# Two attention blocks with feed-forward, then a top-2 routed expert layer

A Trainium2 kernel in raw Bass, and a series of changes to it. Each change is traced through the code, then its result is given.

The 32 sequences are taken as 16 pairs, and `in_turns` runs a software pipeline in which turn n handles pair n - k for each stage, with turns 5 to 14 in a hardware loop. PE, DVE, Activation, Pool and SP each run their own stream, and semaphores that count finished pairs or chunks order them. PSUM banks are shared in time: in the passing kernel `b_y` holds in turn `p_rT`, `p_att`, `p_lg`, `p_vp`, `p_ranks` and `p_y`, while `b_qk` holds the queries and keys. The first attention adds queries to keys on the DVE, applies `tanh` on Activation and reduces on the PE in eight chunks per pair through a ring of four buffers. After the loop, tokens sorted by expert are gathered tile by tile, run through the expert layers, and combined into the output.

## The inputs

The reference program's inputs, by name, type and shape:

~~~text
x: int32 [32, 96]
L0_tok_emb: float32 [8000, 128]
L0_tok_Wq: float32 [128, 128]
L0_tok_bq: float32 [128]
L0_tok_Wk: float32 [128, 128]
L0_tok_bk: float32 [128]
L0_tok_Wv: float32 [128, 128]
L0_tok_bv: float32 [128]
L0_tok_attn_scale: float32 [128]
L0_tok_Wo: float32 [128, 128]
L0_tok_bo: float32 [128]
L0_tok_g1: float32 [128]
L0_tok_beta1: float32 [128]
L0_tok_W1: float32 [128, 512]
L0_tok_bf1: float32 [512]
L0_tok_W2: float32 [512, 128]
L0_tok_bf2: float32 [128]
L0_tok_g2: float32 [128]
L0_tok_beta2: float32 [128]
L0_attn_Wq: float32 [1024, 128]
L0_attn_Wk: float32 [1024, 128]
L0_attn_Wv: float32 [1024, 128]
L0_attn_Wo: float32 [128, 1024]
L0_ffn_ln1_g: float32 [128]
L0_ffn_ln1_b: float32 [128]
L0_ffn_Wr: float32 [128, 64]
L0_ffn_codebook: float32 [64, 64]
L0_ffn_W1: float32 [64, 128, 512]
L0_ffn_b1: float32 [64, 512]
L0_ffn_W2: float32 [64, 512, 128]
L0_ffn_b2: float32 [64, 128]
L0_ffn_Ws1: float32 [128, 256]
L0_ffn_bs1: float32 [256]
L0_ffn_Ws2: float32 [256, 128]
L0_ffn_bs2: float32 [128]
L0_ffn_ffln_g: float32 [128]
L0_ffn_ffln_b: float32 [128]
L0_ffn_Wf1: float32 [128, 512]
L0_ffn_bf1: float32 [512]
L0_ffn_Wf2: float32 [512, 128]
L0_ffn_bf2: float32 [128]
~~~

## The kernel

This version passes the check below. Parts that the changes do not touch are left out, as marked.

~~~python
from contextlib import ExitStack
import concourse.bass as bass
import numpy as np
from concourse import mybir
F32 = mybir.dt.float32
I32 = mybir.dt.int32
U32 = mybir.dt.uint32
ACT = mybir.ActivationFunctionType
ALU = mybir.AluOpType
AX = mybir.AxisListType
B, N, D = 32, 96, 128
G = 2
PAIRS = B // G
TN = G * N
T = B * N
VOCAB, DFF, H = 8000, 512, 8
FC = DFF // D
E, DR, TOPK, DSH = 64, 64, 2, 256
SC2 = DSH // D
TILE = 128
RING = 4
MAXT = -(-((T * TOPK - E) // TILE + E) // RING) * RING
RESULT_LOADS = ((0, 1), (1, 2), (2, PAIRS))
TABN = E * T
QG = 4
SPLIT = 2
QM = N // (QG * SPLIT)
CQ = 3
CPB = QM // CQ
CH = G * CPB
CW = SPLIT * QG * CQ * N
TRING = 4
DEPTH = 5
VC = D + 2
EPS_TOK, EPS = 1e-6, 1e-5
SCALE = 1.0 / float(D) ** 0.5
TEMP = 0.7
SHARED = 0.25
MASKED = 1.0e30
DVE_LINKS = 14
WCOLS = 2 * DFF + FC
ROWS = ["bo", "g2", "beta2", "bs2", "fbf2"]
def known(value):
    return isinstance(value, int)
def wait(eng, sem, value, most=None):
    if known(value):
        if most is not None:
            value = min(value, most)
        if value <= 0:
            return
    eng.wait_ge(sem, value)
def in_turns(eng, body, loop=None):
    first, past = DEPTH, PAIRS - 1
    for n in range(-1, first):
        body(n)
    if loop is not None:
        loop.enter(first)
    with eng.Fori(first, past) as n:
        if loop is not None:
            loop.at(n)
        body(n)
    if loop is not None:
        loop.leave(past)
    for n in range(past, PAIRS + DEPTH):
        body(n)
def at(n, k, stage, *which):
    p = n - k
    if not known(p) or 0 <= p < PAIRS:
        stage(p, *which)
def program(nc, io, out):
    with ExitStack() as ctx:
        def sb(name, shape, dt=F32):
            return ctx.enter_context(nc.sbuf_tensor(name, shape, dt))
        def ps(name):
            return ctx.enter_context(nc.psum_tensor(name, [128, 512], F32))
        tok_dram = nc.dram_tensor("tok_dram", (TOPK * T, D), F32).ap()
        tab_dram = nc.dram_tensor("tab_dram", (TABN, 1), I32).ap()
        eo_dram = nc.dram_tensor("eo_dram", (TOPK * T, D), F32).ap()
# ... lines 79 to 99 left out
        vo = sb("vo", [D, H * D])
        wr = sb("wr", [D, DR])
        cbT = sb("cbT", [DR, E])
        ws1 = sb("ws1", [D, DSH])
        ws2 = sb("ws2", [D, SC2, D])
        wf1 = sb("wf1", [D, DFF])
        wf2 = sb("wf2", [D, FC, D])
        cols = sb("cols", [D, 11 + FC + SC2 + FC])
        bq, bk, ascale = cols[:, 0:1], cols[:, 1:2], cols[:, 2:3]
        ln1_g, ln1_b, ffln_g, ffln_b = (cols[:, i:i + 1] for i in range(3, 7))
        bv, g1, beta1, bf2 = (cols[:, i:i + 1] for i in range(7, 11))
# ... lines 111 to 115 left out
        bs2q = sb("bs2q", [N, D])
        tok_i = sb("tok_i", [N, B], I32)
        tok_f = sb("tok_f", [N, B])
        neg_f = sb("neg_f", [N, B])
        eidx = sb("eidx", [N, B], I32)
        choice = sb("choice", [N, B * TOPK], I32)
        res = sb("res", [N, PAIRS, G, D])
        hall = sb("hall", [D, PAIRS, TN])
        gaps = sb("gaps", [N, PAIRS * G])
        gap_e = sb("gap_e", [N, PAIRS * G])
        wts = sb("wts", [N, PAIRS, G * TOPK])
        tid_now = sb("tid_now", [N, G * TOPK], I32)
        slot_now = sb("slot_now", [N, G * TOPK], I32)
        hm = sb("hm", [N, G, D])
        xs = sb("xs", [N, G, D])
        xT = sb("xT", [D, TN])
        qT = sb("qT", [D, TN])
        bqk = sb("bqk", [D, 1])
        vrow = sb("vrow", [N, G, VC])
        nmax = sb("nmax", [128, SPLIT])
        rsum = sb("rsum", [N, G])
        p1 = sb("p1", [128, SPLIT, N])
        p1T = sb("p1T", [N, G, N])
        x1 = sb("x1", [N, G, D])
        x1h = sb("x1h", [N, G, D])
        x1T = sb("x1T", [D, TN])
        hid = sb("hid", [D, FC, TN])
        xg = sb("xg", [N, G, D])
        h0 = sb("h0", [N, G, D])
        xa = sb("xa", [N, G, D])
        xaT = sb("xaT", [D, TN])
        gT = sb("gT", [D, H, TN])
        vv = sb("vv", [N, G, H * D])
        pr_all = sb("pr", [128, G * H, N])
        pr = pr_all[0:N, :, :]
# ... lines 151 to 156 left out
        tn = sb("tn", [N, G, D])
        rT = sb("rT", [DR, TN])
        top = sb("top", [N, G, 8])
        topi = sb("topi", [N, G, 8], U32)
# ... lines 161 to 167 left out
        slotf = sb("slotf", [N, G * TOPK])
        stat = {n: sb("stat_" + n, [N, G, 6]) for n in ("x1", "x2", "h0", "h1")}
        mv = {n: sb("mv_" + n, [N, G, 2]) for n in ("x1", "x2", "h0", "h1")}
        rstd = {n: sb("rstd_" + n, [N, G]) for n in ("x1", "x2", "h0")}
        ve = {n: sb("ve_" + n, [N, G]) for n in ("x1", "x2", "h0")}
        ve_h = sb("ve_h", [N, 2 * G])
        rstd_h = sb("rstd_h", [N, 2 * G])
# ... lines 175 to 191 left out
        iscatter = sb("iscatter", [TILE, RING], I32)
        hrow = [sb(f"hrow{r}", [TILE, D]) for r in range(RING)]
        hbT = sb("hbT", [D, 2, TILE])
        act_h = sb("act_h", [D, 2, DFF])
        eo = [sb(f"eo{r}", [TILE, D]) for r in range(RING)]
        tbuf = sb("tbuf", [D, 2, CW])
        ring = [tbuf[:, 0, :], tbuf[:, 1, :], spread[:, 4 * H * D:4 * H * D + CW],
                wbuf[:, :, :].rearrange("p a n -> p (a n)")[:, 0:CW]]
        er = spread[0:N, :].rearrange("p (a g k d) -> p a g k d", a=PAIRS, g=G, k=TOPK)
        wl = sb("wl", [N, G * TOPK])
        sh = sb("sh", [D, SC2, TN])
        of = sb("of", [N, G, D])
        hm1, hm2, rh, rh2, fn, fT, fh = x1, xs, x1h, xg, xa, xT, hid
        fstat, fmv, fve, frstd = stat["x1"], mv["x1"], ve["x1"], rstd["x1"]
        b_s, b_qk, b_o, b_t, b_y = ps("b_s"), ps("b_qk"), ps("b_o"), ps("b_t"), ps("b_y")
        big = [ps("big0"), ps("big1"), ps("big2")]
        p_score = b_s[:, 0:SPLIT * N].rearrange("p (s n) -> p s n", s=SPLIT)
        p_k = b_qk[:, TN:2 * TN]
        p_vp = b_y[0:N, 0:G * D].rearrange("p (g n) -> p g n", g=G)
        p_rT = b_y[0:DR, 0:TN]
        p_lg = b_y[0:N, 288:288 + G * E].rearrange("p (g e) -> p g e", g=G)
        p_att = b_y[0:N, 0:G * VC].rearrange("p (g n) -> p g n", g=G)
        p_y = b_y[0:N, 0:G * D].rearrange("p (g n) -> p g n", g=G)
        p_ranks = b_y[0:N, 320:320 + G * E]
        p_rank = p_ranks.rearrange("p (g n) -> p g n", g=G)
        p_o = b_o[0:N, 0:G * D].rearrange("p (g n) -> p g n", g=G)
        s = {n: ctx.enter_context(nc.semaphore("s_" + n)) for n in [
            "ids", "ld_a", "ld_b", "late", "consts", "gate", "pool_c", "tab_init", "setup_mm", "setup",
            "raw_mm", "raw_ev", "emb0", "emb1", "emb2", "xs", "kept", "xs_t", "xT", "qk", "qk_ev", "add", "tanh", "score",
            "nmax", "exp1", "p1t", "p1T", "vp", "vp_ev", "att", "x1", "x1h", "x1_t", "x1T", "x1bT", "f", "f_ev", "y2",
            "x2", "h0_rows", "xa", "xa_t", "xaT", "hg", "hg_ev", "hv", "hv_ev", "s2", "s2_ev", "exp2", "rs2", "pn",
            "t2", "t2_ev", "o_init", "o", "h1n", "res", "tn", "tn_t", "hT", "r", "rT", "lg", "routed", "gap",
            "oh", "rank_ps", "rank", "slot", "tid", "scat", "tn_st", "gap_e", "wts", "chain",
            *[f"{m}_{n}" for m in ("var", "rstd") for n in ("x1", "x2", "h0", "h1")],
            "cnt", "tinfo", "trow", "ttab", "idrows", "idf", "ids_t", "iall", "cg", "cs",
            *[f"{n}{r}" for n in ("w", "h", "st") for r in range(RING)],
            "tr", "hbT", "g1", "silu", "g2", "eo",
            *[f"er{i}" for i in range(len(RESULT_LOADS))], "sh_ps", "sh", "ys", "fve", "frstd", "fn", "fT_ps",
            "fT", "f1", "fa", "f2", "of", "out"]}
        s_w, s_h, s_st = ([s[f"{n}{r}"] for r in range(RING)] for n in ("w", "h", "st"))
        BANK_S = [big[1], big[0], big[2], big[0]]
        BANK_T = [big[1], big[2], big[0], big[2]]
        BANK_G = [big[0], big[1], big[2], big[0]]
        BANK_V = [big[1], big[2], big[0], big[1]]
        block = ctx.enter_context(nc.Block())
        def gate(eng, sem, value):
            eng.wait_ge(sem, value)
            eng.sem_inc(s["gate"], 1)
        def turns_less(eng, n):
            at = MAXT + n
            return eng.value_load(ttab[0:1, at:at + 1], min_val=T * TOPK // TILE // RING - n,
                                  max_val=MAXT // RING - n)
        def pair_of(t, p):
            return t[:, bass.ds(p, 1), :, :].rearrange("p a g d -> p (a g) d")
        @block.sync
        def _(sp):
            def load(dst, src, sem):
                sp.dma_start(dst, src).then_inc(sem, 16)
# ... lines 250 to 274 left out
            def store_tokens(p):
                gate(sp, s["tn"], p + 1)
                rows = tok_dram[bass.ds(p * TN * TOPK, TN * TOPK), :]
                for k in range(TOPK):
                    sp.dma_start(rows.rearrange("(g n k) d -> n g k d", g=G, k=TOPK)[:, :, k, :],
                                 tn[:, :, :]).then_inc(s["tn_st"], 16)
# ... lines 281 to 304 left out
            def store_out(p):
                gate(sp, s["of"], p + 1)
                sp.dma_start(out[bass.ds(p * G, G), :, :].rearrange("g n d -> n g d"),
                             of[:, :, :]).then_inc(s["out"], 16)
# ... lines 309 to 314 left out
        def _(pool):
# ... lines 316 to 341 left out
            def keep_x(p):
                pool.wait_ge(s["xs"], p + 1)
                pool.tensor_copy(pair_of(res, p), xs[:, :, :]).then_inc(s["kept"], 1)
            def root(p, n):
                pool.wait_ge(s["var_" + n], p + 1)
                pool.tensor_tensor(rstd[n][:, :], ve[n][:, :], neghalf[:, 0:G], ALU.pow)\
                    .then_inc(s["rstd_" + n], 1)
            def roots_h1(p):
                pool.wait_ge(s["var_h1"], p + 1)
                pool.tensor_tensor(rstd_h[:, :], ve_h[:, :], neghalf[:, :], ALU.pow).then_inc(s["rstd_h1"], 1)
            def normalise(p, k):
                pool.wait_ge(s["rs2"], 4 * p + k + 1)
                v = pr[:, 4 * k:4 * k + 4, :]
                pool.tensor_tensor(v, v, rs2[:, 4 * k:4 * k + 4].unsqueeze(2).to_broadcast([N, 4, N]),
                                   ALU.mult).then_inc(s["pn"], 1)
            def take_ids(p):
                if known(p) and p == 0:
                    pool.wait_ge(s["tab_init"], 16)
# ... lines 360 to 363 left out
                gate(pool, s["tid"], p + 1)
            def scatter_ids(p, g):
                for k in range(TOPK):
                    j = g * TOPK + k
                    pool.indirect_dma_start(
                        tab_dram, bass.IndirectOffsetOnAxis(ap=slot_now[:, j:j + 1].bitcast(U32), axis=0),
                        tid_now[:, j:j + 1], None, bounds_check=TABN - 1,
                        oob_is_err=False).then_inc(s["scat"], 16)
            def body(n):
                at(n, 2, root, "x2")
                at(n, 3, normalise, 1)
                at(n, 2, root, "h0")
                at(n, 3, normalise, 2)
                at(n, 3, normalise, 3)
                at(n, 5, scatter_ids, 1)
                at(n, 1, root, "x1")
                at(n, -1, keep_x)
                at(n, 3, roots_h1)
                at(n, 2, normalise, 0)
                at(n, 4, take_ids)
                at(n, 4, scatter_ids, 0)
            in_turns(pool, body)
            pool.wait_ge(s["scat"], 16 * TOPK * B)
            pool.wait_ge(s["tinfo"], 1)
            pool.indirect_dma_start(
                idrows[:, :], None, tab_dram.rearrange("(a b) n -> a (b n)", b=TILE),
                bass.IndirectOffsetOnAxis(ap=trow[:, :].bitcast(U32), axis=0),
                bounds_check=TABN // TILE - 1, oob_is_err=False).then_inc(s["idrows"], 16)
            pool.wait_ge(s["ttab"], 1)
            turns = turns_less(pool, 0)
            pool.wait_ge(s["tn_st"], 16 * TOPK * PAIRS)
            def gather_tile(u, r, again=True):
                t = u * RING + r
                gate(pool, s["cg"], t + 1)
                if again:
                    gate(pool, s["tr"], t - RING + 1)
                pool.indirect_dma_start(
                    hrow[r][:, :], None, tok_dram,
# ... lines 402 to 437 left out
            def rstd_last(p):
                pool.wait_ge(s["fve"], p + 1)
                pool.tensor_tensor(frstd[:, :], fve[:, :], neghalf[:, 0:G], ALU.pow).then_inc(s["frstd"], 1)
# ... lines 441 to 444 left out
        def _(act):
            act.preload_act_table(ACT.Exp)
            def tanh(p, c):
                act.wait_ge(s["add"], p * CH + c + 1)
                v = ring[c % TRING]
                act.activation(v, v, ACT.Tanh).then_inc(s["tanh"], 1)
            def xT_copy(p):
                act.wait_ge(s["xs_t"], p + 1)
                act.activation(xT[:, :], b_t[:, 0:TN], ACT.Identity).then_inc(s["xT"], 1)
            def exp1(p):
                act.wait_ge(s["nmax"], p + 1)
                for x in range(SPLIT):
                    last = act.activation(p1[:, x, :], p_score[:, x, :], ACT.Exp, bias=nmax[:, x:x + 1])
                last.then_inc(s["exp1"], 1)
            def x1T_affine(p):
                act.wait_ge(s["x1_t"], p + 1)
                act.activation(x1T[:, :], b_t[:, 0:TN], ACT.Identity, bias=beta1, scale=g1).then_inc(s["x1T"], 1)
                act.activation(x1bT[:, :], b_t[:, 0:TN], ACT.Identity, bias=b1f2[:, :], scale=g1)\
                    .then_inc(s["x1bT"], 1)
# ... lines 464 to 470 left out
            def xaT_copy(p):
                act.wait_ge(s["xa_t"], p + 1)
                act.activation(xaT[:, :], b_t[:, 0:TN], ACT.Identity).then_inc(s["xaT"], 1)
            def g_copy(p, k):
                act.wait_ge(s["hg"], 4 * p + k + 1)
                act.activation(gT[:, 2 * k:2 * k + 2, :].rearrange("p a n -> p (a n)"),
                               BANK_G[k][:, 0:2 * TN], ACT.Identity).then_inc(s["hg_ev"], 1)
            def vv_copy(p, k):
                act.wait_ge(s["hv"], 4 * p + k + 1)
                act.activation(vv[:, k // 2, (k % 2) * 512:(k % 2 + 1) * 512],
                               BANK_V[k][0:N, :], ACT.Identity).then_inc(s["hv_ev"], 1)
            def exp2(p, k):
                act.wait_ge(s["s2_ev"], 4 * p + k + 1)
                for j in range(4 * k, 4 * k + 4):
                    last = act.activation(pr[:, j, :], pr[:, j, :], ACT.Exp, bias=mx2[:, j:j + 1],
                                          scale=-1.0, accum_out=es2[:, j:j + 1])
                last.then_inc(s["exp2"], 1)
            def prT_copy(p, k):
                act.wait_ge(s["t2"], 4 * p + k + 1)
                act.activation(prT[:, 4 * k:4 * k + 4, :].rearrange("p a n -> p (a n)"),
                               BANK_T[k][0:N, 0:4 * N], ACT.Identity).then_inc(s["t2_ev"], 1)
            def hT_affine(p):
                act.wait_ge(s["tn_t"], p + 1)
                act.activation(hall[:, bass.ds(p, 1), :].rearrange("p a n -> p (a n)"), b_t[:, 0:TN],
                               ACT.Identity, bias=ln1_b, scale=ln1_g).then_inc(s["hT"], 1)
            def rT_copy(p):
                act.wait_ge(s["r"], p + 1)
                act.activation(rT[:, :], p_rT, ACT.Identity).then_inc(s["rT"], 1)
            def body(n):
                at(n, 0, tanh, 1)
# ... lines 501 to 588 left out
            def f_affine(p):
                act.wait_ge(s["fT_ps"], p + 1)
                act.activation(fT[:, :], b_o[:, 0:TN], ACT.Identity, bias=ffln_b, scale=ffln_g)\
                    .then_inc(s["fT"], 1)
            def step(p):
                silu_last(p - 1)
                silu_shared(p + 1)
                f_affine(p)
# ... lines 597 to 606 left out
        def _(dve):
            class Chain:
                count, base, first = 0, None, 0
                def __init__(self, links):
                    self.links = links
                def link(self, ins):
                    self.count += 1
                    ins.then_inc(s["chain"], 1)
                def now(self):
                    return self.count if self.base is None else self.base + self.count
                def wait(self):
                    dve.wait_ge(s["chain"], self.now())
                def gate(self):
                    gate(dve, s["chain"], self.now())
                def enter(self, n):
                    self.start, self.first = self.count, n
                def at(self, n):
                    self.base = n * self.links + (self.start - self.first * self.links)
                    self.count = 0
                def leave(self, n):
                    assert self.count == self.links, self.count
                    self.base, self.count = None, self.start + (n - self.first) * self.links
            ch = Chain(DVE_LINKS)
            dve.wait_ge(s["ids"], 16)
            ch.link(dve.tensor_copy(tok_f[:, :], tok_i[:, :]))
            ch.wait()
            ch.link(dve.tensor_scalar(neg_f[:, :], tok_f[:, :], 0.0, float(VOCAB), ALU.is_lt, ALU.mult))
            ch.wait()
            ch.link(dve.tensor_tensor(tok_f[:, :], tok_f[:, :], neg_f[:, :], ALU.add))
            ch.wait()
            dve.tensor_scalar(eidx[:, :], tok_f[:, :], 0.0, float(VOCAB - 1), ALU.max, ALU.min).then_inc(s["ids"], 1)
            dve.wait_ge(s["ld_a"], 16 * 5)
            dve.tensor_scalar(bv_all[:, :], ident[:, 0:N], 0.0, bv, ALU.mult, ALU.add)
            dve.tensor_tensor(bqk[:, :], bq, bk, ALU.add)
            dve.tensor_tensor(b1f2[:, :], beta1, bf2, ALU.add)
            dve.wait_ge(s["pool_c"], 4)
            dve.tensor_copy(apad[:, 31:32], ascale).then_inc(s["consts"], 1)
            def qk_evac(p):
                dve.wait_ge(s["qk"], p + 1)
                wait(dve, s["add"], p * CH)
                dve.tensor_scalar(qT[:, :], b_qk[:, 0:TN], bqk[:, :], None, ALU.add).then_inc(s["qk_ev"], 1)
                dve.wait_ge(s["qk_ev"], p + 1)
            def add(p, c):
                wait(dve, s["score"], p * CH + c - TRING + 1)
                g, cc = c // CPB, c % CPB
                qv = qT[:, g * N:(g + 1) * N].rearrange("p (x m) -> p x m", m=QM)[:, :, CQ * cc:CQ * cc + CQ]
                kv = p_k[:, g * N:(g + 1) * N]
                dve.tensor_tensor(
                    ring[c % TRING].rearrange("p (x m n) -> p x m n", m=CQ, n=N),
                    qv.unsqueeze(3).to_broadcast([D, SPLIT * QG, CQ, N]),
                    kv.unsqueeze(1).unsqueeze(1).to_broadcast([D, SPLIT * QG, CQ, N]), ALU.add)\
                    .then_inc(s["add"], 1)
            def x_rows(p):
                if known(p) and p == 0:
                    dve.wait_ge(s["emb0"], 16 * G)
                elif known(p) and p <= 2:
                    dve.wait_ge(s["emb1"], 16 * G * 2)
                else:
                    dve.wait_ge(s["emb2"], 16 * G * (PAIRS - 3))
                wait(dve, s["xs_t"], p)
                wait(dve, s["kept"], p)
                dve.scalar_tensor_tensor(xs[:, :, :], pair_of(res, p), float(np.float32(D) ** np.float32(0.5)),
                                         pe_rows[:, :].unsqueeze(1).to_broadcast([N, G, D]),
                                         ALU.mult, ALU.add).then_inc(s["xs"], 1)
# ... lines 671 to 680 left out
            def products(p):
                if not (known(p) and p == 0):
                    return
                for i in range(4):
# ... lines 685 to 689 left out
                    else:
                        dve.tensor_copy(dst, bank[:, :]).then_inc(s["raw_ev"], 1)
            def v_rows(p):
                dve.wait_ge(s["vp"], p + 1)
                wait(dve, s["att"], p)
                dve.tensor_tensor(vrow[:, :, 0:D], p_vp, v_bias[:, :].unsqueeze(1).to_broadcast([N, G, D]),
                                  ALU.add).then_inc(s["vp_ev"], 1)
            def softmax1_max(p):
                dve.wait_ge(s["score"], CH * (p + 1))
                dve.tensor_reduce(nmax[:, :], p_score, AX.X, ALU.max, negate=True).then_inc(s["nmax"], 1)
            def p1T_copy(p):
                dve.wait_ge(s["p1t"], p + 1)
                dve.tensor_copy(p1T[:, :, :].rearrange("p g (x m) -> p x g m", m=QM),
                                b_t[0:N, 0:SPLIT * 128].rearrange("p (x r) -> p x r", r=32)[:, :, 0:G * QM]
                                .rearrange("p x (g m) -> p x g m", g=G)).then_inc(s["p1T"], 1)
# ... lines 705 to 720 left out
            def x1_rows(p):
# ... lines 722 to 725 left out
                for g in range(G):
                    last = dve.scalar_tensor_tensor(x1[:, g, :], p_att[:, g, 0:D], rsum[:, g:g + 1],
                                                    pair_of(res, p)[:, g, :], ALU.mult, ALU.add)
                last.then_inc(s["x1"], 1)
                dve.wait_ge(s["x1"], p + 1)
                variance(p, "x1", x1)
            def x1_norm(p):
                dve.wait_ge(s["rstd_x1"], p + 1)
                for g in range(G):
                    last = dve.tensor_scalar(x1h[:, g, :], x1[:, g, :], mv["x1"][:, g, 0:1], rstd["x1"][:, g:g + 1],
                                             ALU.subtract, ALU.mult)
                last.then_inc(s["x1h"], 1)
            def x2_rows(p):
                dve.wait_ge(s["y2"], p + 1)
                variance(p, "x2", p_y)
                for g in range(G):
                    last = dve.scalar_tensor_tensor(xg[:, g, :], p_y[:, g, :], mv["x2"][:, g, 0:1],
                                                    row["g2"][:, :], ALU.subtract, ALU.mult)
                last.then_inc(s["x2"], 1)
            def x2_norm(p):
                dve.wait_ge(s["rstd_x2"], p + 1)
                dve.wait_ge(s["x2"], p + 1)
                wait(dve, s["o_init"], p)
                for g in range(G):
                    last = dve.scalar_tensor_tensor(h0[:, g, :], xg[:, g, :], rstd["x2"][:, g:g + 1],
                                                    row["beta2"][:, :], ALU.mult, ALU.add)
                last.then_inc(s["h0_rows"], 1)
# ... lines 753 to 770 left out
            def inv_sums(p, k):
                dve.wait_ge(s["exp2"], 4 * p + k + 1)
                dve.reciprocal(rs2[:, 4 * k:4 * k + 4], es2[:, 4 * k:4 * k + 4]).then_inc(s["rs2"], 1)
            def h1_stats(p):
                dve.wait_ge(s["o"], p + 1)
                variance(p, "h1", p_o)
# ... lines 777 to 789 left out
            def route(p):
                gate(dve, s["lg"], p + 1)
                for g in range(G):
                    last = dve.max(top[:, g, :], p_lg[:, g, :])
                ch.link(last)
                ch.gate()
                for g in range(G):
                    last = dve.max_index(topi[:, g, :], top[:, g, :], p_lg[:, g, :])
                last.then_inc(s["routed"], 1)
                dve.tensor_tensor(gaps[:, bass.ds(p * G, G)], top[:, :, 1], top[:, :, 0],
                                  ALU.subtract).then_inc(s["gap"], 1)
            def one_hot(p):
# ... lines 802 to 811 left out
                dve.tensor_tensor(cums[:, 1, :], cums[:, 0, :], ohs[:, 0, :], ALU.add).then_inc(s["oh"], 1)
            def ranks(p):
                gate(dve, s["rank_ps"], p + 1)
                for g in range(G):
                    for k in range(TOPK):
                        j = g * TOPK + k
                        last = dve.tensor_tensor_reduce(rjunk[:, j, :], p_rank[:, g, :], oh[:, g, k, :], 1.0, 0.0,
                                                        ALU.mult, ALU.add, rank[:, j:j + 1])
                last.then_inc(s["rank"], 1)
                dve.tensor_tensor(cums[:, 0, :], cums[:, 1, :], ohs[:, 1, :], ALU.add)
                dve.wait_ge(s["rank"], p + 1)
                ch.link(dve.scalar_tensor_tensor(slotf[:, :], topf[:, :], float(T), rank[:, :], ALU.mult, ALU.add))
                wait(dve, s["scat"], p * 16 * G * TOPK)
                ch.wait()
                dve.tensor_scalar(slot_now[:, :], slotf[:, :], 1.0, None, ALU.mult).then_inc(s["slot"], 1)
            def body(n):
# ... lines 828 to 833 left out
                at(n, 1, p1T_copy)
                at(n, 2, x2_norm)
                at(n, 3, inv_sums, 2)
                at(n, 0, add, 4)
                at(n, 0, setup)
                at(n, 2, xa_norm)
                at(n, 3, inv_sums, 3)
                at(n, 4, route)
                at(n, 0, add, 5)
                at(n, -1, x_rows)
                at(n, 1, x1_rows)
                at(n, 4, one_hot)
                at(n, 0, add, 6)
                at(n, 1, x1_norm)
                at(n, 0, v_rows)
                at(n, 0, add, 7)
                at(n, 2, mask_max, 0)
                at(n, 0, products)
                at(n, 3, h1_stats)
                at(n, -1, qk_evac)
                at(n, -1, add, 0)
                at(n, 4, ranks)
                at(n, 2, mask_max, 1)
                at(n, -1, add, 1)
                at(n, 2, inv_sums, 0)
                at(n, 3, h1_norm)
                at(n, 2, mask_max, 2)
            in_turns(dve, body, ch)
            dve.wait_ge(s["cnt"], 1)
            ch.link(dve.tensor_scalar(cnti[:, :], b_t[0:MAXT, 0:E], float(TILE - 1), None, ALU.add))
            ch.wait()
            ch.link(dve.tensor_scalar(cnti[:, :], cnti[:, :], TILE.bit_length() - 1, None, ALU.logical_shift_right))
            ch.wait()
            ch.link(dve.tensor_copy(ntf[:, :], cnti[:, :]))
            ch.link(dve.memset(cntf[:, :], 1.0))
            ch.wait()
            ch.link(dve.tensor_tensor_scan(tend[:, :], cntf[:, :], ntf[:, :], 0.0, ALU.mult, ALU.add))
            ch.wait()
            ch.link(dve.tensor_scalar(le[:, :], tend[:, :], iota_t[0:MAXT, 0:1], None, ALU.is_le))
# ... lines 873 to 896 left out
            dve.wait_ge(s["trow"], 1)
            dve.tensor_copy(ttab[0:1, :], b_y[0:1, 0:MAXT + 3]).then_inc(s["ttab"], 1)
            dve.wait_ge(s["ttab"], 1)
            turns = turns_less(dve, 0)
# ... lines 901 to 911 left out
            def hb_affine(u, r):
                t = u * RING + r
                dve.wait_ge(s["tr"], t + 1)
                dve.tensor_scalar(hbT[:, r % 2, :], b_t[:, 0:TILE], ln1_g, ln1_b, ALU.mult, ALU.add)\
                    .then_inc(s["hbT"], 1)
            def eo_copy(u, r):
                t = u * RING + r
                dve.wait_ge(s["g2"], t + 1)
                if not (isinstance(u, int) and u == 0):
                    dve.wait_ge(s_st[r], 16 * u)
                dve.tensor_tensor(eo[r][:, :], [b_s, b_qk][r % 2][:, 0:D], b2buf[:, r, :], ALU.add)\
                    .then_inc(s["eo"], 1)
            def turn(u, before):
# ... lines 925 to 976 left out
            def output(p):
# ... lines 978 to 981 left out
                for g in range(G):
                    last = dve.tensor_tensor(of[:, g, :], [b_s, b_qk][g][0:N, 0:D], rh[:, g, :], ALU.add)
                last.then_inc(s["of"], 1)
            ch2 = Chain(8)
# ... lines 986 to 1004 left out
        def _(pe):
            pe.wait_ge(s["ld_a"], 16 * 5)
            def score(p, c):
                if c == 0:
                    if known(p) and p == 0:
                        pe.wait_ge(s["consts"], 1)
                    wait(pe, s["exp1"], p)
                pe.wait_ge(s["tanh"], p * CH + c + 1)
                g, cc = c // CPB, c % CPB
                t = ring[c % TRING].rearrange("p (s a m n) -> p s a m n", s=SPLIT, a=QG, m=CQ)
                for m in range(CQ):
                    line = QM * g + CQ * cc + m
                    for a in range(QG):
                        last = pe.matmul(b_s[32 * a:32 * a + 32, 0:SPLIT * N], apad[:, 31 - line:63 - line],
                                         t[:, :, a, m, :], start=(line == 0), stop=(line == G * QM - 1))
                last.then_inc(s["score"], 1)
            def xs_turn(p):
                pe.wait_ge(s["xs"], p + 1)
                for g in range(G):
                    last = pe.transpose(b_t[:, g * N:(g + 1) * N], xs[:, g, :], ident[0:N, 0:N])
                last.then_inc(s["xs_t"], 1)
            def qk(p):
                pe.wait_ge(s["xT"], p + 1)
                wait(pe, s["add"], p * CH)
                for i in range(2):
                    last = pe.matmul(b_qk[:, i * TN:(i + 1) * TN], wqk[:, i, :], xT[:, :], start=True, stop=True)
                last.then_inc(s["qk"], 1)
            def setup(p):
                if not (known(p) and p == 0):
                    return
                pe.wait_ge(s["ld_b"], 16 * (2 + len(ROWS)))
                pe.matmul(big[0][:, 0:D], wvT[:, :], wo[:, :], start=True, stop=True)
                pe.matmul(big[0][0:N, D:2 * D], bv_all[:, :], wo[:, :], start=True, stop=True)\
                    .then_inc(s["setup_mm"], 1)
            def v_rows(p):
                if known(p) and p == 0:
                    pe.wait_ge(s["setup"], 1)
                wait(pe, s["routed"], p - 3)
                wait(pe, s["x1"], p)
                for g in range(G):
                    last = pe.matmul(p_vp[:, g, :], xT[:, g * N:(g + 1) * N], wvo[:, :], start=True, stop=True)
                last.then_inc(s["vp"], 1)
            def products(p):
                if not (known(p) and p == 0):
                    return
                pe.wait_ge(s["late"], 16 * 14)
                pe.wait_ge(s["vp_ev"], 1)
                for i in range(4):
                    bank = [big[0], big[1], big[2], b_o][i]
                    for j in range(4):
                        h = (i % 2) * 4 + j
                        a, b = (1, 0) if i < 2 else (2, 3)
                        last = pe.matmul(bank[:, j * D:(j + 1) * D], raw[:, a, h * D:(h + 1) * D],
                                         raw[:, b, h * D:(h + 1) * D], start=True, stop=True)
                    last.then_inc(s["raw_mm"], 1)
            def p1_turn(p):
                pe.wait_ge(s["exp1"], p + 1)
                wait(pe, s["hT"], p - 2)
                for x in range(SPLIT):
                    last = pe.transpose(b_t[0:N, x * 128:(x + 1) * 128], p1[:, x, :], ident[:, :])
                last.then_inc(s["p1t"], 1)
            def attend1(p):
                pe.wait_ge(s["p1T"], p + 1)
                pe.wait_ge(s["vp_ev"], p + 1)
                wait(pe, s["x2"], p)
                wait(pe, s["rT"], p - 2)
                for g in range(G):
                    last = pe.matmul(p_att[:, g, :], p1T[:, g, :], vrow[:, g, :], start=True, stop=True)
                last.then_inc(s["att"], 1)
            def x1_turn(p):
                pe.wait_ge(s["x1h"], p + 1)
                wait(pe, s["xT"], p + 3, PAIRS)
                for g in range(G):
                    last = pe.transpose(b_t[:, g * N:(g + 1) * N], x1h[:, g, :], ident[0:N, 0:N])
                last.then_inc(s["x1_t"], 1)
            def ffn1(p, k):
                if k == 0:
                    pe.wait_ge(s["x1T"], p + 1)
                    if known(p) and p == 0:
                        pe.wait_ge(s["raw_ev"], 4)
                    wait(pe, s["hv_ev"], 4 * p - 2)
                else:
                    wait(pe, s["s2_ev"], 4 * p - 3)
                for j in range(2):
                    c = 2 * k + j
                    last = pe.matmul([big[2], big[1]][k][:, j * TN:(j + 1) * TN], w1[:, c * D:(c + 1) * D],
                                     x1T[:, :], start=True, stop=True)
                last.then_inc(s["f"], 1)
            def ffn2(p):
                pe.wait_ge(s["x1"], p + 1)
                wait(pe, s["rank"], p - 2)
                wait(pe, s["vp_ev"], p + 2, PAIRS)
                pe.wait_ge(s["x1bT"], p + 1)
                pe.wait_ge(s["f_ev"], 2 * p + 2)
                for g in range(G):
                    pe.matmul(p_y[:, g, :], x1bT[:, g * N:(g + 1) * N], ident[:, :], start=True, stop=False)
                    for c in range(FC):
                        last = pe.matmul(p_y[:, g, :], hid[:, c, g * N:(g + 1) * N], w2[:, c, :],
                                         start=False, stop=(c == FC - 1))
                last.then_inc(s["y2"], 1)
            def xa_turn(p):
                pe.wait_ge(s["xa"], p + 1)
                for g in range(G):
                    last = pe.transpose(b_t[:, g * N:(g + 1) * N], xa[:, g, :], ident[0:N, 0:N])
                last.then_inc(s["xa_t"], 1)
            def heads_g(p, k):
                if k == 0:
                    pe.wait_ge(s["xaT"], p + 1)
                    wait(pe, s["t2_ev"], 4 * p - 1)
# ... lines 1114 to 1157 left out
            def o_begin(p):
                wait(pe, s["res"], p)
                pe.matmul(b_o[0:N, 0:G * D], ident[0:N, 0:N], h0[:, :, :].rearrange("p g d -> p (g d)"),
                          start=True, stop=False).then_inc(s["o_init"], 1)
            def attend2(p, k):
                pe.wait_ge(s["t2_ev"], 4 * p + k + 1)
                pe.wait_ge(s["hv_ev"], 4 * p + k + 1)
                g = k // 2
                for h in range((k % 2) * 4, (k % 2) * 4 + 4):
                    last = pe.matmul(p_o[:, g, :], prT[:, g * H + h, :], vv[:, g, h * D:(h + 1) * D],
                                     start=False, stop=(k == 3 and h == H - 1))
                if k == 3:
                    last.then_inc(s["o"], 1)
            def tn_turn(p):
                pe.wait_ge(s["tn"], p + 1)
                for g in range(G):
                    last = pe.transpose(b_t[:, g * N:(g + 1) * N], tn[:, g, :], ident[0:N, 0:N])
                last.then_inc(s["tn_t"], 1)
            def router(p):
                pe.wait_ge(s["hT"], p + 1)
                wait(pe, s["x2"], p + 3, PAIRS)
                pe.matmul(p_rT, wr[:, :], hall[:, bass.ds(p, 1), :].rearrange("p a n -> p (a n)"),
                          start=True, stop=True).then_inc(s["r"], 1)
            def logits(p):
                pe.wait_ge(s["rT"], p + 1)
                for g in range(G):
                    last = pe.matmul(p_lg[:, g, :], rT[:, g * N:(g + 1) * N], cbT[:, :], start=True, stop=True)
                last.then_inc(s["lg"], 1)
            def ranks(p):
                pe.wait_ge(s["oh"], p + 1)
                wait(pe, s["vp_ev"], p + 5, PAIRS)
                pe.matmul(p_ranks, tri[:, :], ohs[:, :, :].rearrange("p g e -> p (g e)"), start=True, stop=False)
                pe.matmul(p_ranks, ones[:, 0:N], cums[:, :, :].rearrange("p g e -> p (g e)"),
                          start=False, stop=True).then_inc(s["rank_ps"], 1)
            def body(n):
                at(n, 3, scores, 3)
                at(n, 3, pr_turn, 0)
                at(n, 3, o_begin)
                at(n, 4, tn_turn)
                at(n, 0, score, 0)
                at(n, 1, p1_turn)
                at(n, 3, pr_turn, 1)
                at(n, 4, router)
                at(n, 0, setup)
                at(n, 0, score, 1)
                at(n, 1, attend1)
                at(n, 4, logits)
                at(n, 3, pr_turn, 2)
                at(n, 3, heads_v, 3)
                at(n, 3, attend2, 0)
                at(n, 2, xa_turn)
                at(n, 0, score, 2)
                at(n, 3, pr_turn, 3)
                at(n, 2, heads_g, 0)
                at(n, 2, heads_g, 1)
                at(n, 3, attend2, 1)
                at(n, 0, score, 3)
                at(n, 0, v_rows)
                at(n, -1, xs_turn)
                at(n, 2, heads_g, 2)
                at(n, 2, heads_g, 3)
                at(n, 2, heads_v, 0)
                at(n, 3, attend2, 2)
                at(n, 1, x1_turn)
                at(n, 0, score, 4)
                at(n, 2, heads_v, 1)
                at(n, 2, heads_v, 2)
                at(n, 2, scores, 0)
                at(n, 4, ranks)
                at(n, 3, attend2, 3)
                at(n, 1, ffn1, 0)
                at(n, 0, products)
                at(n, 0, score, 5)
                at(n, -1, qk)
                at(n, 2, scores, 1)
                at(n, 1, ffn1, 1)
                at(n, 0, score, 6)
                at(n, 2, scores, 2)
                at(n, 1, ffn2)
                at(n, 0, score, 7)
            in_turns(pe, body)
            pe.wait_ge(s["slot"], PAIRS)
            pe.matmul(b_t[0:MAXT, 0:E], ones[:, 0:MAXT], cum, start=True, stop=True).then_inc(s["cnt"], 1)
            pe.wait_ge(s["tinfo"], 1)
            pe.matmul(b_y[0:1, 0:MAXT], tinfo[:, 0:1], ident[0:MAXT, 0:MAXT], start=True, stop=True)
            for i in range(3):
                last = pe.matmul(b_y[0:1, MAXT + i:MAXT + i + 1], tinfo[:, 1 + i:2 + i],
                                 ident[0:MAXT, 0:1], start=True, stop=True)
            last.then_inc(s["trow"], 1)
            pe.wait_ge(s["idf"], 1)
            pe.transpose(b_o[:, 0:MAXT], idf[:, :], ident[0:MAXT, 0:MAXT]).then_inc(s["ids_t"], 1)
# ... lines 1249 to 1264 left out
            def expert2(u, r, before):
# ... lines 1266 to 1270 left out
                elif before is not None:
                    pe.wait_ge(s["eo"], before * RING + RING - 1)
                o = [b_s, b_qk][r % 2][:, 0:D]
                for c in range(FC):
                    last = pe.matmul(o, act_h[:, r % 2, c * TILE:(c + 1) * TILE],
# ... lines 1276 to 1312 left out
            def f_turn(p):
                pe.wait_ge(s["fn"], p + 1)
                for g in range(G):
                    last = pe.transpose(b_o[:, g * N:(g + 1) * N], fn[:, g, :], ident[0:N, 0:N])
                last.then_inc(s["fT_ps"], 1)
# ... lines 1318 to 1326 left out
            def last2(p):
                if not (isinstance(p, int) and p == 0):
                    pe.wait_ge(s["of"], p)
                for c in range(FC):
                    pe.wait_ge(s["fa"], FC * p + c + 1)
                    for g in range(G):
                        last = pe.matmul([b_s, b_qk][g][0:N, 0:D], fh[:, c, g * N:(g + 1) * N], wf2[:, c, :],
                                         start=(c == 0), stop=(c == FC - 1))
                last.then_inc(s["f2"], 1)
# ... lines 1336 to 1387 left out
def kernel(**inputs):
# ... lines 1389 to 1392 left out
    io = {n: nc.dram_tensor("in_" + n, a.shape, mybir.dt.from_np(a.dtype), kind="ExternalInput").ap()
          for n, a in arrays.items()}
    out = nc.dram_tensor("out", (B, N, D), F32, kind="ExternalOutput").ap()
# ... lines 1396 to 1399 left out
~~~

## The check

Each version is built for the chip and then run in the instruction-level simulator with its race detector on. The run must end, and the outputs must be finite and agree with the reference within bounds. A version can fail by a data race (a PSUM bank conflict among them), a semaphore race, a deadlock, NaN or inf, wrong values, a read of memory that it has not written, or a refusal by the build. The simulator fills memory that was never written with NaN and refuses most reads of bytes that still belong to an earlier tile.

## Change 1, to the kernel above

This one passes the check and is taken as given; a later change starts from it.

~~~diff
--- before.py
+++ after.py
@@ -1093,7 +1093,6 @@
             def ffn2(p):
                 pe.wait_ge(s["x1"], p + 1)
                 wait(pe, s["rank"], p - 2)
-                wait(pe, s["vp_ev"], p + 2, PAIRS)
                 pe.wait_ge(s["x1bT"], p + 1)
                 pe.wait_ge(s["f_ev"], 2 * p + 2)
                 for g in range(G):
@@ -1175,7 +1174,7 @@
                 last.then_inc(s["tn_t"], 1)
             def router(p):
                 pe.wait_ge(s["hT"], p + 1)
-                wait(pe, s["x2"], p + 3, PAIRS)
+                wait(pe, s["qk_ev"], p + 5, PAIRS)
                 pe.matmul(p_rT, wr[:, :], hall[:, bass.ds(p, 1), :].rearrange("p a n -> p (a n)"),
                           start=True, stop=True).then_inc(s["r"], 1)
             def logits(p):
~~~

## Change 2, on top of change 1

~~~diff
--- before.py
+++ after.py
@@ -130,7 +130,7 @@
         xs = sb("xs", [N, G, D])
         xT = sb("xT", [D, TN])
         qT = sb("qT", [D, TN])
-        bqk = sb("bqk", [D, 1])
+        kT = sb("kT", [D, TN])
         vrow = sb("vrow", [N, G, VC])
         nmax = sb("nmax", [128, SPLIT])
         rsum = sb("rsum", [N, G])
@@ -206,10 +206,9 @@
         b_s, b_qk, b_o, b_t, b_y = ps("b_s"), ps("b_qk"), ps("b_o"), ps("b_t"), ps("b_y")
         big = [ps("big0"), ps("big1"), ps("big2")]
         p_score = b_s[:, 0:SPLIT * N].rearrange("p (s n) -> p s n", s=SPLIT)
-        p_k = b_qk[:, TN:2 * TN]
-        p_vp = b_y[0:N, 0:G * D].rearrange("p (g n) -> p g n", g=G)
-        p_rT = b_y[0:DR, 0:TN]
-        p_lg = b_y[0:N, 288:288 + G * E].rearrange("p (g e) -> p g e", g=G)
+        p_vp = b_qk[0:N, 0:G * D].rearrange("p (g n) -> p g n", g=G)
+        p_rT = b_qk[0:DR, 0:TN]
+        p_lg = b_qk[0:N, 256:256 + G * E].rearrange("p (g e) -> p g e", g=G)
         p_att = b_y[0:N, 0:G * VC].rearrange("p (g n) -> p g n", g=G)
         p_y = b_y[0:N, 0:G * D].rearrange("p (g n) -> p g n", g=G)
         p_ranks = b_y[0:N, 320:320 + G * E]
@@ -378,10 +377,10 @@
                 at(n, 5, scatter_ids, 1)
                 at(n, 1, root, "x1")
                 at(n, -1, keep_x)
+                at(n, 4, take_ids)
+                at(n, 4, scatter_ids, 0)
                 at(n, 3, roots_h1)
                 at(n, 2, normalise, 0)
-                at(n, 4, take_ids)
-                at(n, 4, scatter_ids, 0)
             in_turns(pool, body)
             pool.wait_ge(s["scat"], 16 * TOPK * B)
             pool.wait_ge(s["tinfo"], 1)
@@ -637,20 +636,20 @@
             dve.tensor_scalar(eidx[:, :], tok_f[:, :], 0.0, float(VOCAB - 1), ALU.max, ALU.min).then_inc(s["ids"], 1)
             dve.wait_ge(s["ld_a"], 16 * 5)
             dve.tensor_scalar(bv_all[:, :], ident[:, 0:N], 0.0, bv, ALU.mult, ALU.add)
-            dve.tensor_tensor(bqk[:, :], bq, bk, ALU.add)
             dve.tensor_tensor(b1f2[:, :], beta1, bf2, ALU.add)
             dve.wait_ge(s["pool_c"], 4)
             dve.tensor_copy(apad[:, 31:32], ascale).then_inc(s["consts"], 1)
             def qk_evac(p):
                 dve.wait_ge(s["qk"], p + 1)
                 wait(dve, s["add"], p * CH)
-                dve.tensor_scalar(qT[:, :], b_qk[:, 0:TN], bqk[:, :], None, ALU.add).then_inc(s["qk_ev"], 1)
+                dve.tensor_scalar(qT[:, :], b_qk[:, 0:TN], bq, None, ALU.add)
+                dve.tensor_scalar(kT[:, :], b_qk[:, TN:2 * TN], bk, None, ALU.add).then_inc(s["qk_ev"], 1)
                 dve.wait_ge(s["qk_ev"], p + 1)
             def add(p, c):
                 wait(dve, s["score"], p * CH + c - TRING + 1)
                 g, cc = c // CPB, c % CPB
                 qv = qT[:, g * N:(g + 1) * N].rearrange("p (x m) -> p x m", m=QM)[:, :, CQ * cc:CQ * cc + CQ]
-                kv = p_k[:, g * N:(g + 1) * N]
+                kv = kT[:, g * N:(g + 1) * N]
                 dve.tensor_tensor(
                     ring[c % TRING].rearrange("p (x m n) -> p x m n", m=CQ, n=N),
                     qv.unsqueeze(3).to_broadcast([D, SPLIT * QG, CQ, N]),
@@ -848,11 +847,11 @@
                 at(n, 0, v_rows)
                 at(n, 0, add, 7)
                 at(n, 2, mask_max, 0)
+                at(n, 4, ranks)
+                at(n, -1, qk_evac)
+                at(n, -1, add, 0)
                 at(n, 0, products)
                 at(n, 3, h1_stats)
-                at(n, -1, qk_evac)
-                at(n, -1, add, 0)
-                at(n, 4, ranks)
                 at(n, 2, mask_max, 1)
                 at(n, -1, add, 1)
                 at(n, 2, inv_sums, 0)
@@ -1025,7 +1024,7 @@
                 last.then_inc(s["xs_t"], 1)
             def qk(p):
                 pe.wait_ge(s["xT"], p + 1)
-                wait(pe, s["add"], p * CH)
+                wait(pe, s["vp_ev"], p)
                 for i in range(2):
                     last = pe.matmul(b_qk[:, i * TN:(i + 1) * TN], wqk[:, i, :], xT[:, :], start=True, stop=True)
                 last.then_inc(s["qk"], 1)
@@ -1040,7 +1039,7 @@
                 if known(p) and p == 0:
                     pe.wait_ge(s["setup"], 1)
                 wait(pe, s["routed"], p - 3)
-                wait(pe, s["x1"], p)
+                wait(pe, s["qk_ev"], p + 1)
                 for g in range(G):
                     last = pe.matmul(p_vp[:, g, :], xT[:, g * N:(g + 1) * N], wvo[:, :], start=True, stop=True)
                 last.then_inc(s["vp"], 1)
@@ -1067,7 +1066,6 @@
                 pe.wait_ge(s["p1T"], p + 1)
                 pe.wait_ge(s["vp_ev"], p + 1)
                 wait(pe, s["x2"], p)
-                wait(pe, s["rT"], p - 2)
                 for g in range(G):
                     last = pe.matmul(p_att[:, g, :], p1T[:, g, :], vrow[:, g, :], start=True, stop=True)
                 last.then_inc(s["att"], 1)
@@ -1184,7 +1182,7 @@
                 last.then_inc(s["lg"], 1)
             def ranks(p):
                 pe.wait_ge(s["oh"], p + 1)
-                wait(pe, s["vp_ev"], p + 5, PAIRS)
+                wait(pe, s["x1"], p + 4, PAIRS)
                 pe.matmul(p_ranks, tri[:, :], ohs[:, :, :].rearrange("p g e -> p (g e)"), start=True, stop=False)
                 pe.matmul(p_ranks, ones[:, 0:N], cums[:, :, :].rearrange("p g e -> p (g e)"),
                           start=False, stop=True).then_inc(s["rank_ps"], 1)
@@ -1200,34 +1198,34 @@
                 at(n, 0, setup)
                 at(n, 0, score, 1)
                 at(n, 1, attend1)
-                at(n, 4, logits)
                 at(n, 3, pr_turn, 2)
                 at(n, 3, heads_v, 3)
                 at(n, 3, attend2, 0)
                 at(n, 2, xa_turn)
+                at(n, 4, logits)
                 at(n, 0, score, 2)
                 at(n, 3, pr_turn, 3)
                 at(n, 2, heads_g, 0)
                 at(n, 2, heads_g, 1)
                 at(n, 3, attend2, 1)
+                at(n, 0, v_rows)
                 at(n, 0, score, 3)
-                at(n, 0, v_rows)
                 at(n, -1, xs_turn)
                 at(n, 2, heads_g, 2)
                 at(n, 2, heads_g, 3)
                 at(n, 2, heads_v, 0)
                 at(n, 3, attend2, 2)
+                at(n, 4, ranks)
                 at(n, 1, x1_turn)
                 at(n, 0, score, 4)
                 at(n, 2, heads_v, 1)
                 at(n, 2, heads_v, 2)
                 at(n, 2, scores, 0)
-                at(n, 4, ranks)
+                at(n, -1, qk)
                 at(n, 3, attend2, 3)
                 at(n, 1, ffn1, 0)
                 at(n, 0, products)
                 at(n, 0, score, 5)
-                at(n, -1, qk)
                 at(n, 2, scores, 1)
                 at(n, 1, ffn1, 1)
                 at(n, 0, score, 6)
~~~

`p_vp`, `p_rT` and `p_lg` move from `b_y` to `b_qk`, `kT` copies the keys to SBUF, and several waits and turn positions change with them. Two things are to be checked: whether every value in `b_qk` has been read before `qk`, `v_rows` or `router` next writes that bank, and whether the reordered PE, DVE and Pool bodies contain no cycle of waits.

In turn n the PE writes `b_qk` as `router` and `logits` for pair n - 4, `v_rows` for n, `qk` for n + 1. `router` and `v_rows` await `qk_ev` at n + 1, raised by the second `tensor_scalar` of `qk_evac`. `logits` awaits `rT`, `v_rows` awaits `routed` at n - 3, and `qk` awaits `vp_ev` at n + 1. In turn 16 `router` follows `score` 7 of turn 15, which needed `add` 7, queued behind `v_rows` on the DVE, a strict FIFO (the Trainium skill, "PSUM — Partial Sum Buffer"). From turn 17 the previous turn's `ranks` awaited `oh`, raised behind `route`. Every reader precedes the next writer. In `b_y` the waits on `x2`, `x1`, `oh` and `rank` still order `p_att`, `p_ranks` and `p_y`.

`route` needs `logits`, and `x1_rows` needs `attend1`. PE `ranks` needs `x1` and `oh`, which stand ahead of `v_rows` on the DVE. `qk` needs that `v_rows`, whose `vp` comes earlier. DVE `ranks`, `qk_evac` and `add` 0 need `rank_ps`, `qk` and `score` 4, issued in time. Pool's `take_ids` before `roots_h1` matches DVE `ranks` before `h1_stats`. No circle closes.

Verdict: it passes the check.

Result: the version passed the check.

## Change 3, on top of change 2

~~~diff
--- before.py
+++ after.py
@@ -1172,7 +1172,7 @@
                 last.then_inc(s["tn_t"], 1)
             def router(p):
                 pe.wait_ge(s["hT"], p + 1)
-                wait(pe, s["qk_ev"], p + 5, PAIRS)
+                wait(pe, s["x2"], p + 3, PAIRS)
                 pe.matmul(p_rT, wr[:, :], hall[:, bass.ds(p, 1), :].rearrange("p a n -> p (a n)"),
                           start=True, stop=True).then_inc(s["r"], 1)
             def logits(p):
@@ -1182,7 +1182,7 @@
                 last.then_inc(s["lg"], 1)
             def ranks(p):
                 pe.wait_ge(s["oh"], p + 1)
-                wait(pe, s["x1"], p + 4, PAIRS)
+                wait(pe, s["vp_ev"], p + 5, PAIRS)
                 pe.matmul(p_ranks, tri[:, :], ohs[:, :, :].rearrange("p g e -> p (g e)"), start=True, stop=False)
                 pe.matmul(p_ranks, ones[:, 0:N], cums[:, :, :].rearrange("p g e -> p (g e)"),
                           start=False, stop=True).then_inc(s["rank_ps"], 1)
~~~

`router` waits on `x2` instead of `qk_ev`, and the PE's `ranks` waits on `vp_ev` instead of `x1`. Two things are to be checked: whether `x2` at `p + 3` implies that `qk_evac` has read `b_qk` before `p_rT` is written there, and whether the remaining waits, with `vp_ev` capped at `PAIRS`, imply that `x1_rows` has read `p_att` before `ranks` writes `b_y`.

In turn n `router`, for pair n - 4, overwrites what `qk` left for pair n. Ahead of it in the PE body, `score` 0 of pair n awaits `tanh` at 8n + 1, and `tanh` awaits `add` at 8n + 1. `add` 0 follows `dve.wait_ge(s["qk_ev"], p + 1)`, so both halves have been read whatever `x2` counts. Turns 16 to 19 bring no new `qk`; the last `p_vp` was read ahead of `add` 7, which `score` 7 of turn 15 needed. Up to turn 16 the `x2` count, n - 1, is the one `attend1` awaits shortly after; from turn 17 it is 16, which `y2` of turn 16 supplies, so it blocks nothing.

`x1_rows` for pair n - 1 reads `p_att` and waits for its own `x1`. Behind it the DVE body calls `one_hot`, whose last line raises `oh`. `ranks` still holds `pe.wait_ge(s["oh"], p + 1)`, so that read is over in every turn. `vp_ev` at n + 1 lies later on the DVE and needs `vp`, `att`, `score` 2 for `add` 6 and Pool's `rstd_x1` for `x1_norm`, none of which waits on this `ranks`. In turn 16 the cap makes it 16, a count of turn 15, and `oh` at 13 alone carries the order.

Verdict: it passes the check.

Result: the version passed the check.

## Change 4, to the kernel above

~~~diff
--- before.py
+++ after.py
@@ -1206,13 +1206,14 @@
                 at(n, 3, heads_v, 3)
                 at(n, 3, attend2, 0)
                 at(n, 2, xa_turn)
+                at(n, 4, logits)
                 at(n, 0, score, 2)
                 at(n, 3, pr_turn, 3)
                 at(n, 2, heads_g, 0)
                 at(n, 2, heads_g, 1)
                 at(n, 3, attend2, 1)
+                at(n, 0, v_rows)
                 at(n, 0, score, 3)
-                at(n, 0, v_rows)
                 at(n, -1, xs_turn)
                 at(n, 2, heads_g, 2)
                 at(n, 2, heads_g, 3)
~~~

The PE's body gains a call of `logits` after `xa_turn`, beside the one after `attend1`, and `v_rows` moves ahead of `score` 3. Two things are to be checked: whether `route`, waiting for `lg` at `p + 1`, reads `p_lg` while no `logits` matmul writes it, and whether the `routed` and `x1` counts that `v_rows` awaits are reachable without `score` 3.

`logits` for pair p waits only for `rT` at p + 1, writes `p_lg` in `b_y` and adds one to `lg`. In turn 4, with p = 0, the first call brings `lg` to 1; `route` passes its gate and its `dve.max` calls read `p_lg`. The PE goes on to `xa_turn`, which waits on `xa`; the DVE calls `xa_norm` before `route`. Then comes the second `logits` of the same pair, whose `rT` at 1 is already met. It counts neither `chain` nor `routed`, so PE matmuls and DVE reads meet unordered in one bank, on partitions 0 to 95. The Trainium skill, "PSUM — Partial Sum Buffer", calls this an error with wrong data read.

`v_rows` awaits `routed` at n - 3 and `x1` at n. Both lie ahead of `add` 6 on the DVE, and `add` 5 needs only `score` 1, so both are reachable without `score` 3.

The doubled `lg` also admits `route` of pair 1 early, but that is turn 5. The collision in turn 4 comes first.

Verdict: it fails with a data race.

Result: the version failed with a data race.

~~~text
PsumBankConflict: PSUM bank conflict (core 0): PE WRITE(b_y) and the earlier DVE READ(b_y) both use PSUM bank 4, partitions 0-31, and nothing orders them: the earlier instruction is DVE instruction #237 and engine PE is only synchronized with DVE instructions through #234. Two engines may not access one 2048-byte PSUM bank within the same 32-partition quadrant at the same time, reads included and whether or not their bytes overlap (here partitions 0-95 on DVE and 0-95 on PE): the bank is one single-ported RAM per partition and the hardware does not arbitrate. On trn2 the NEFF runs to completion and NRT reports TRAINIUM_NC_ERROR_TYPE_PSUM_COLLISION (NRT_EXEC_COMPLETED_WITH_ERR, code 1004), a colliding read can return corrupted data and a colliding Activation or DVE write is mostly dropped; measured for every pairing of a PE write, an Activation read or write and a DVE read or write in one block, clean across quadrants and across banks. Order the two with a semaphore wait, or put them on different banks. (neuron-cc's scheduler fences such pairs, in a pass concourse does not run; Tile serializes the accesses to each PSUM bank.)
[cut]
~~~

## Change 5, on top of change 2

~~~diff
--- before.py
+++ after.py
@@ -1039,7 +1039,7 @@
                 if known(p) and p == 0:
                     pe.wait_ge(s["setup"], 1)
                 wait(pe, s["routed"], p - 3)
-                wait(pe, s["qk_ev"], p + 1)
+                wait(pe, s["x1"], p)
                 for g in range(G):
                     last = pe.matmul(p_vp[:, g, :], xT[:, g * N:(g + 1) * N], wvo[:, :], start=True, stop=True)
                 last.then_inc(s["vp"], 1)
@@ -1091,6 +1091,7 @@
             def ffn2(p):
                 pe.wait_ge(s["x1"], p + 1)
                 wait(pe, s["rank"], p - 2)
+                wait(pe, s["vp_ev"], p + 2, PAIRS)
                 pe.wait_ge(s["x1bT"], p + 1)
                 pe.wait_ge(s["f_ev"], 2 * p + 2)
                 for g in range(G):
~~~

The PE's `v_rows` waits on `x1` at `p` instead of `qk_ev` at `p + 1`, and `ffn2` again waits on `vp_ev`. Two things are to be checked: whether `qk_evac` has read both halves of `b_qk` before `v_rows` writes `p_vp` there, and whether the DVE can reach the awaited `x1` and `vp_ev` counts without PE work queued behind those waits.

PE `v_rows` of pair n writes `p_vp` over columns 0 to 255 of `b_qk`, where `qk` left queries in 0 to 191 and keys in 192 to 383. `qk_evac` reads both, raises `qk_ev` on the second read, and the DVE waits for that count before `add` 0. In the PE body `score` 0 of the same pair precedes `v_rows` and awaits `tanh` at 8n + 1, which awaits `add` at 8n + 1. Both halves are therefore read in each of turns 0 to 15.

`x1` at n comes from `x1_rows` of pair n - 1. Ahead of it the DVE needs `score` 0 and 1 for `add` 4 and 5, `logits` for `route`, and `attend1`; the PE issues all of these before `v_rows`. `ffn2` of pair n - 1 awaits `vp_ev` at n + 1, which needs `vp` from this turn's `v_rows`, `att` at n, and `score` 2 for `add` 6. All stand ahead of `ffn2`. In turn 16 the cap of 16 equals the count of turn 15. Neither wait has its supplier queued behind it.

Verdict: it passes the check.

Result: the version passed the check.

## Change 6, on top of change 2

~~~diff
--- before.py
+++ after.py
@@ -847,11 +847,11 @@
                 at(n, 0, v_rows)
                 at(n, 0, add, 7)
                 at(n, 2, mask_max, 0)
-                at(n, 4, ranks)
+                at(n, 0, products)
+                at(n, 3, h1_stats)
                 at(n, -1, qk_evac)
                 at(n, -1, add, 0)
-                at(n, 0, products)
-                at(n, 3, h1_stats)
+                at(n, 4, ranks)
                 at(n, 2, mask_max, 1)
                 at(n, -1, add, 1)
                 at(n, 2, inv_sums, 0)
@@ -1024,7 +1024,7 @@
                 last.then_inc(s["xs_t"], 1)
             def qk(p):
                 pe.wait_ge(s["xT"], p + 1)
-                wait(pe, s["vp_ev"], p)
+                wait(pe, s["add"], p * CH)
                 for i in range(2):
                     last = pe.matmul(b_qk[:, i * TN:(i + 1) * TN], wqk[:, i, :], xT[:, :], start=True, stop=True)
                 last.then_inc(s["qk"], 1)
~~~

On the DVE, `products` and `h1_stats` move ahead of `qk_evac` and `ranks` moves behind `add` 0, while `qk` waits on `add` instead of `vp_ev`. Two things are to be checked: whether `add` at `p * CH` implies that `v_rows` has read `p_vp` before `qk` overwrites `b_qk`, and whether the new DVE order forms no cycle with the PE and Pool waits.

`CH` is 8, so `qk` of pair n + 1 awaits `add` at 8(n + 1), eight for each of pairs 0 to n. `add` 0 of pair n + 1 cannot contribute, because it follows `qk_evac`, which awaits this very `qk`. The count therefore includes `add` 7 of pair n, which stands directly behind `v_rows` of pair n on the DVE. VectorE's queue is strict FIFO (the Trainium skill, "PSUM — Partial Sum Buffer"), so `p_vp` has been read before `b_qk` is overwritten.

`h1_stats` of pair n - 3 awaits `o` at n - 2 from `attend2` 3, which the PE issues behind `qk`. `qk` needs only `xT` and `add` 7, whose DVE work precedes `h1_stats`, so the PE moves on and supplies `o`. In turn 0 `products` follows `qk` likewise and needs `vp_ev` at 1, already given. `add` 0 needs `score` 4, and DVE `ranks` needs `rank_ps`; both PE calls precede `qk`. `ranks` does not wait for `rstd_h1`, and `h1_norm` comes after it, so Pool's `take_ids` ahead of `roots_h1` closes no circle.

Verdict: it passes the check.

Result: the version passed the check.

## Change 7, on top of change 2

~~~diff
--- before.py
+++ after.py
@@ -1221,11 +1221,12 @@
                 at(n, 2, heads_v, 1)
                 at(n, 2, heads_v, 2)
                 at(n, 2, scores, 0)
-                at(n, -1, qk)
+                at(n, 4, ranks)
                 at(n, 3, attend2, 3)
                 at(n, 1, ffn1, 0)
                 at(n, 0, products)
                 at(n, 0, score, 5)
+                at(n, -1, qk)
                 at(n, 2, scores, 1)
                 at(n, 1, ffn1, 1)
                 at(n, 0, score, 6)
~~~

The PE's body gains a call of `ranks` after `scores` 0, beside the one after `attend2` 2, and `qk` moves behind `score` 5. Two things are to be checked: whether the DVE's `ranks`, waiting on `rank_ps`, reads `p_ranks` and updates `cums` while no PE `ranks` uses them, and whether no PE step now ahead of `qk` depends on `qk_evac` of that turn.

PE `ranks` for pair p waits for `oh` at p + 1 and `x1` at p + 4, writes `p_ranks` in `b_y` and raises `rank_ps`. In turn 4, with p = 0, the first call brings `rank_ps` to 1, which lets DVE `ranks` through its gate to the `tensor_tensor_reduce` reads of `p_rank`. After `scores` 0 the PE reaches the second call, whose `oh` at 1 and `x1` at 4 are already met. Neither wait counts `rank`; `ffn2` does, further on. The second call's two matmuls write the bank while the DVE reads it on the same partitions, unordered.

The second call also reads `cums` while DVE `ranks` rewrites `cums[:, 0, :]`. That addition is queued behind the four reduces, so the `b_y` pair is met first.

Ahead of `qk` now stand `attend2` 3, `ffn1` 0, `products` and `score` 5. They await `t2_ev`, `hv_ev`, `x1T`, `raw_ev` of turn 0, `late`, `vp_ev` at 1 and, through `tanh`, `add` 5, none of which needs this turn's `qk_evac`. That place holds; the doubled `ranks` is a race on `b_y`.

Verdict: it fails with a data race.

Result: the version failed with a data race.

~~~text
PsumBankConflict: PSUM bank conflict (core 0): DVE READ(b_y) and the earlier PE WRITE(b_y) both use PSUM bank 4, partitions 0-31, and nothing orders them: the earlier instruction is PE instruction #681 and engine DVE is only synchronized with PE instructions through #679. Two engines may not access one 2048-byte PSUM bank within the same 32-partition quadrant at the same time, reads included and whether or not their bytes overlap (here partitions 0-95 on PE and 0-95 on DVE): the bank is one single-ported RAM per partition and the hardware does not arbitrate. On trn2 the NEFF runs to completion and NRT reports TRAINIUM_NC_ERROR_TYPE_PSUM_COLLISION (NRT_EXEC_COMPLETED_WITH_ERR, code 1004), a colliding read can return corrupted data and a colliding Activation or DVE write is mostly dropped; measured for every pairing of a PE write, an Activation read or write and a DVE read or write in one block, clean across quadrants and across banks. Order the two with a semaphore wait, or put them on different banks. (neuron-cc's scheduler fences such pairs, in a pass concourse does not run; Tile serializes the accesses to each PSUM bank.)
[cut]
~~~
